# A change to a kernel

A Trainium2 kernel in Tile for eight cores. Each change is traced through the code before it is run; then its result is given, and at the end why.

## The inputs

From the reference program:

~~~python
kernel_name = 'mk_xattn_ffn_d1_seqx_r4_7cc1a6'
~~~

The reference program's inputs, by name, type and shape, before any split over the cores:

~~~text
x: bfloat16 [4, 1024, 256]
ctx_1024: bfloat16 [4, 77, 256]
L0_xattn_w_q: bfloat16 [256, 256]
L0_xattn_b_q: bfloat16 [256]
L0_xattn_w_kv: bfloat16 [512, 256]
L0_xattn_b_kv: bfloat16 [512]
L0_xattn_w_out: bfloat16 [256, 256]
L0_xattn_b_out: bfloat16 [256]
L0_ffn_wg: bfloat16 [256, 8]
L0_ffn_fc1_w: bfloat16 [8, 1024, 256]
L0_ffn_fc1_b: bfloat16 [8, 1024]
L0_ffn_fc2_w: bfloat16 [8, 1024, 256]
L0_ffn_fc2_b: bfloat16 [8, 256]
L0_ffn_ln_gamma: bfloat16 [256]
L0_ffn_ln_beta: bfloat16 [256]
~~~

## The kernel

This version passes the check below.

~~~python
import contextlib
import numpy as np
import ml_dtypes
import concourse.bass as bass
import concourse.tile as tile
from concourse import mybir
from concourse.libnrt import PhysicalAddress, get_dma_mask_from_physical, logical_to_physical_core_id
F32 = mybir.dt.float32
BF16 = mybir.dt.bfloat16
F16 = mybir.dt.float16
I32 = mybir.dt.int32
U32 = mybir.dt.uint32
AX = mybir.AxisListType
OP = mybir.AluOpType
ACTF = mybir.ActivationFunctionType
ET = mybir.EngineType
P = 128
D = 256
T = 4
NTOK = 512
NH = 16
HD = 16
NK = 77
E = 8
HF = 1024
HC = 8
CAP = 1280.0
NSLOT = 1024
EPS_LN = 1e-5
EPS_GATE = 1.1920929e-07
GROUP = [list(range(8))]
def input_shard_spec():
    return {
        "x": (("core_a", "core_b"), "hbm", None),
        "ctx_1024": (("core_a", "core_b"), None, None),
        "L0_ffn_fc1_w": (("core_a", "core_b", "hbm"), None, None),
    }
NG = 3
GH = [6, 6, 4]
GW = 512
CH = [(g, j, min(P, GH[g] * NK - j * P), 6 * g + ([0, 1, 3, 4] if g < 2 else [0, 1, 1])[j])
      for g in range(NG) for j in range(4 if g < 2 else 3)]
NC = len(CH)
def _const(nc, name, arr, dt):
    np_dt = {BF16: ml_dtypes.bfloat16, F32: np.float32, F16: np.float16}[dt]
    return nc.inline_tensor(np.ascontiguousarray(arr).astype(np_dt), name=name)
def kernel(tc, ins, outs):
    with contextlib.ExitStack() as st:
        _kernel(tc, ins, outs, st)
def _kernel(tc, ins, outs, st):
    nc = tc.nc
    x, ctx = ins["x"], ins["ctx_1024"]
    out = outs[0]
    def nosync(a, b):
        tc.add_manual_dep(a.ins, b.ins.name, mybir.DependencyInfo(mybir.DependencyClass.NoSync, mybir.DependencyReason.DATA), reason="order")
    def sync(a, b):
        tc.add_manual_dep(a.ins, b.ins.name, mybir.DependencyInfo(mybir.DependencyClass.Sync, mybir.DependencyReason.DATA), reason="order")
    ar = np.arange(P)
    blk = (ar[:, None] // HD == np.arange(6)[None, :]).astype(np.float32)
    up = (ar[:, None] < ar[None, :]).astype(np.float32)
    lo = (ar[:, None] > ar[None, :]).astype(np.float32)
    vm = np.zeros((P, NC, 3), np.float32)
    for n, (gi, j, r, h0) in enumerate(CH):
        for q in range(r):
            vm[q, n, 6 * gi + (j * P + q) // NK - h0] = 1.0
    vm2 = vm.reshape(P, -1)
    bfc = np.concatenate([np.eye(P), blk, up, lo, np.ones((P, P)), vm2], axis=1)
    c_bf = _const(nc, "c_bf", bfc, BF16)
    NBF = bfc.shape[1]
    selst = np.zeros((32, NG, GW), np.float32)
    for gi in range(NG):
        for q in range(GH[gi] * NK):
            selst[q // NK, gi, q] = -1.0
    c_sel = _const(nc, "c_sel", selst, BF16)
    c_io = _const(nc, "c_io", np.broadcast_to(np.arange(1, NSLOT + 1)[None, :], (P, NSLOT)), F16)
    scanpat = np.tile(np.array([0, 1, 1, 1.0]), 16)
    f32c = np.concatenate([np.broadcast_to(np.concatenate([np.arange(8), np.ones(32), scanpat])[None, :], (P, 104)),
                           np.arange(8)[None, :] * P + ar[:, None]], axis=1)
    c_f32 = _const(nc, "c_f32", f32c, F32)
    pref = (np.arange(8)[None, :] < np.arange(8)[:, None]).astype(np.float32)
    c_pref = _const(nc, "c_pref", pref, F32)
    cp = st.enter_context(tc.sbuf_pool(name="cp", bufs=1))
    wp = st.enter_context(tc.sbuf_pool(name="wp", bufs=1))
    sp = st.enter_context(tc.sbuf_pool(name="sp", bufs=1))
    front = contextlib.ExitStack()
    psa = front.enter_context(tc.psum_pool(name="psa", bufs=2))
    def pt_(tag, shape, dt=F32, name="t"):
        return psa.tile(shape, dt, tag=tag, name=name, bufs={"pa": 2, "pp": 3, "po": 1, "pt": 2}[tag])
    st.enter_context(tc.manual_schedule(engines={ET.PE, ET.Activation, ET.DVE, ET.Pool}))
    x_sb = sp.tile([P, T, D], BF16, name="x_sb")
    xv = x[0].rearrange("(p t) d -> p t d", t=T)
    idt = cp.tile([P, P + 6], BF16, name="idt")
    ident, blkm = idt[:, 0:P], idt[:, P:P + 6]
    nc.sync.dma_start(out=x_sb[:, 0:2], in_=xv[:, 0:2])
    nc.scalar.dma_start(out=x_sb[:, 2:4], in_=xv[:, 2:4])
    nc.scalar.dma_start(out=idt[:], in_=c_bf[:, 0:P + 6])
    ctx_sb = sp.tile([NK, D], BF16, name="ctx_sb")
    nc.scalar.dma_start(out=ctx_sb[:], in_=ctx[0])
    wkv_n = wp.tile([P, 4, D], BF16, name="wkv_n")
    nc.sync.dma_start(out=wkv_n[:], in_=ins["L0_xattn_w_kv"].rearrange("(c p) i -> p c i", p=P))
    wq_n = wp.tile([P, 2, D], BF16, name="wq_n")
    nc.sync.dma_start(out=wq_n[:], in_=ins["L0_xattn_w_q"].rearrange("(c p) i -> p c i", p=P))
    w1_n = wp.tile([P, HC, D], BF16, name="w1_n", tag="w1y")
    nc.sync.dma_start(out=w1_n[:], in_=ins["L0_ffn_fc1_w"][0].rearrange("(p c) d -> p c d", c=HC))
    kc = cp.tile([P, NBF - P - 6], BF16, name="kc")
    nc.sync.dma_start(out=kc[:], in_=c_bf[:, P + 6:])
    upm, lom, ones = (kc[:, i * P:(i + 1) * P] for i in range(3))
    vmask = kc[:, 3 * P:].rearrange("p (j h) -> p j h", h=3)
    wo_n = wp.tile([P, 2, D], BF16, name="wo_n")
    nc.sync.dma_start(out=wo_n[:], in_=ins["L0_xattn_w_out"].rearrange("(c p) i -> p c i", p=P))
    zero = cp.tile([P, 512], BF16, name="zero")
    nc.vector.memset(zero[:], 0.0)
    eps = cp.tile([P, 1], F32, name="eps")
    nc.vector.memset(eps[:], EPS_LN)
    brow = cp.tile([3, D], BF16, name="brow")
    bkv = ins["L0_xattn_b_kv"].rearrange("(h two d) -> two h d", two=2, d=HD)
    nc.gpsimd.dma_start(out=brow[0:1, :], in_=ins["L0_xattn_b_q"][None, :])
    nc.gpsimd.dma_start(out=brow[1:2, :].rearrange("p (h d) -> p h d", d=HD), in_=bkv[0][None])
    nc.gpsimd.dma_start(out=brow[2:3, :], in_=ins["L0_xattn_b_out"][None, :])
    pads = cp.tile([P, 2, D], BF16, name="pads")
    kbd = sp.tile([P, NG, GW], BF16, name="kbd")
    for gi in range(NG):
        nc.vector.memset(kbd[0:96, gi, GH[gi] * NK:], 0.0)
    nc.vector.memset(kbd[64:96, 2, :], 0.0)
    mpads = [sp.tile([P, NG, P], BF16, name="mpad%d" % i) for i in range(2)]
    qT = sp.tile([P, NG, NTOK], BF16, name="qT")
    nc.vector.memset(qT[64:96, 2], 0.0)
    nc.vector.memset(qT[96:128], 0.0)
    wqT = wp.tile([P, 2, 320], BF16, name="wqT")
    nc.gpsimd.memset(pads[:], 0.0)
    nc.gpsimd.memset(wqT[:, :, 256:], 0.0)
    wg_sb = cp.tile([P, 2, E], BF16, name="wg_sb")
    nc.gpsimd.dma_start(out=wg_sb[:], in_=ins["L0_ffn_wg"].rearrange("(c p) e -> p c e", p=P))
    nc.gpsimd.dma_start(out=pads[0:1, 0, :].rearrange("p (h d) -> p h d", d=HD), in_=bkv[1][None])
    nc.gpsimd.dma_start(out=pads[0:1, 1, :], in_=ins["L0_xattn_b_out"][None, :])
    for i in range(2):
        nc.gpsimd.memset(mpads[i][:], 0.0)
    nc.sync.dma_start(out=kbd[96:128], in_=c_sel[:, :, :])
    fcol = cp.tile([P, f32c.shape[1]], F32, name="fcol")
    nc.sync.dma_start(out=fcol[:], in_=c_f32[:, :])
    iota_e, ones32, scanp, slotidx = fcol[:, 0:8], fcol[:, 8:40], fcol[:, 40:104], fcol[:, 104:112]
    iota = cp.tile([P, NSLOT], F16, name="iota")
    nc.sync.dma_start(out=iota[:], in_=c_io[:, :])
    b1_bf = cp.tile([P, E, HC], BF16, name="b1_bf")
    rows = cp.tile([8, D], BF16, name="rows")
    prow = cp.tile([1, 8], F32, name="prow")
    ga_bc = cp.tile([P, D], BF16, name="ga_bc")
    be_bc = cp.tile([P, D], BF16, name="be_bc")
    w2 = wp.tile([P, E, HC, D], BF16, name="w2")
    w2_loads = [nc.sync.dma_start(out=w2[:, e], in_=ins["L0_ffn_fc2_w"][e].rearrange("(p c) d -> p c d", c=HC)) for e in range(E)]
    act_set = nc.scalar.preload_act_table_set("natural_log_exp_and_others")
    def warm(n):
        z = pt_("pa", [P, 512], name="warm")
        for _ in range(n):
            nc.tensor.matmul(z[:], zero[:, 0:P], zero[:], start=True, stop=True)
    st1 = sp.tile([P, T, 6], F32, name="st1")
    mv1 = sp.tile([P, T, 2], F32, name="mv1")
    rs1 = sp.tile([P, T], F32, name="rs1")
    nb1 = sp.tile([P, T], F32, name="nb1")
    xh1 = sp.tile([P, T, D], BF16, name="xh1")
    xh1T = sp.tile([P, 2, T, P], BF16, name="xh1T")
    wkvT = wp.tile([P, 2, 2 * D], BF16, name="wkvT")
    woT = wp.tile([P, 2, 2, P], BF16, name="woT")
    ctxT = sp.tile([P, 2, 9, NK], BF16, name="ctxT")
    xT = sp.tile([P, 2, T, P], BF16, name="xT")
    bcol = cp.tile([P, 16], F32, name="bcol")
    bqk = cp.tile([P, NG, 3], F32, name="bqk")
    bob = cp.tile([P, 2], BF16, name="bob")
    warm(8)
    for h in range(2):
        for t in (2 * h, 2 * h + 1):
            nc.vector.bn_stats(st1[:, t, :], x_sb[:, t, :])
        for t in (2 * h, 2 * h + 1):
            nc.vector.bn_aggr(mv1[:, t, :], st1[:, t, :])
        ts = slice(2 * h, 2 * h + 2)
        nc.scalar.activation(rs1[:, ts], mv1[:, ts, 1], ACTF.Ln, bias=eps[:])
        nc.scalar.activation(rs1[:, ts], rs1[:, ts], ACTF.Exp, scale=-0.5)
    def norm1(t):
        nc.vector.tensor_scalar(xh1[:, t, :], x_sb[:, t, :], mv1[:, t, 0:1], rs1[:, t:t + 1], OP.subtract, OP.mult)
    def x1T(h):
        xp = pt_("pa", [P, 2, 2, P], BF16, name="xTp")
        for c in range(2):
            for t in range(2):
                nc.tensor.transpose(xp[:, c, t, :], xh1[:, 2 * h + t, c * P:(c + 1) * P], ident)
        return xp
    cTp = pt_("pp", [P, 2, P], BF16, name="cTp")
    for c in range(2):
        nc.tensor.transpose(cTp[:, c, 0:NK], ctx_sb[:, c * P:(c + 1) * P], ident[0:NK, 0:NK])
    norm1(0)
    norm1(1)
    nc.vector.tensor_copy(ctxT[:, :, 0, :], cTp[:, :, 0:NK])
    wkvp = pt_("pt", [P, 2, 4, P], BF16, name="wkvp")
    for ci in range(2):
        for co in range(4):
            nc.tensor.transpose(wkvp[:, ci, co, :], wkv_n[:, co, ci * P:(ci + 1) * P], ident)
    wkvs = wkvp[:].rearrange("p i a o -> p i (a o)").rearrange("p i (h two d) -> p two i h d", two=2, d=HD)
    wkvd = wkvT[:].rearrange("p i (two h d) -> p two i h d", two=2, d=HD)
    nc.scalar.copy(wkvd[:, 0], wkvs[:, 0])
    norm1(2)
    norm1(3)
    wqp = pt_("pp", [P, 2, 2, P], BF16, name="wqp")
    for ci in range(2):
        for co in range(2):
            nc.tensor.transpose(wqp[:, ci, co, :], wq_n[:, co, ci * P:(ci + 1) * P], ident)
    xp0 = x1T(0)
    nc.scalar.copy(wqT[:, :, 0:256], wqp[:].rearrange("p i a o -> p i (a o)"))
    pb = pt_("pt", [P, 20], BF16, name="pb")
    for gi in range(NG):
        w = 16 * GH[gi]
        nc.tensor.transpose(pb[0:w, 4 * gi:4 * gi + 3], brow[:, 96 * gi:96 * gi + w], ident[0:3, 0:3])
    for c in range(2):
        nc.tensor.transpose(pb[:, 12 + 4 * c:15 + 4 * c], brow[:, c * P:(c + 1) * P], ident[0:3, 0:3])
    xp1 = x1T(1)
    nc.vector.tensor_copy(xh1T[:, :, 0:2], xp0[:])
    nc.vector.tensor_copy(bqk[0:96, 0:2], pb[0:96, 0:8].rearrange("p (g k) -> p g k", k=4)[:, :, 0:3])
    nc.vector.tensor_copy(bqk[0:64, 2], pb[0:64, 8:11])
    nc.scalar.copy(xh1T[:, :, 2:4], xp1[:])
    pk = pt_("po", [P, NG, NK], name="pk")
    for gi in range(NG):
        w = P if gi < 2 else 64
        for ci in range(2):
            nc.tensor.matmul(pk[0:w, gi], wkvT[:, ci, 96 * gi:96 * gi + w], ctxT[:, ci, 0, :], start=(ci == 0), stop=(ci == 1))
    kT = sp.tile([P, NG, NK], BF16, name="kT")
    def kbias(gi):
        w = 16 * GH[gi]
        nc.vector.tensor_scalar(kT[0:w, gi], pk[0:w, gi], bqk[0:w, gi, 1:2], None, OP.add)
    def kb(eng, gi):
        w, n = 16 * GH[gi], GH[gi]
        eng.tensor_tensor(kbd[0:w, gi, 0:n * NK].rearrange("p (h k) -> p h k", k=NK), kT[0:w, gi, None, :].to_broadcast([w, n, NK]),
                          blkm[0:w, 0:n, None].to_broadcast([w, n, NK]), OP.mult)
    kbias(0)
    kbias(2)
    kb(nc.gpsimd, 2)
    kb(nc.vector, 0)
    kbias(1)
    kb(nc.gpsimd, 1)
    for c in range(2):
        nc.gpsimd.tensor_copy(ctxT[:, c, 1:9, :], ctxT[:, c, 0:1, :].to_broadcast([P, 8, NK]))
    def q_mm(h, gi):
        w = 16 * GH[gi]
        ts = slice(2 * h * P, 2 * (h + 1) * P)
        pq = pt_("pp", [P, 2 * P], name="pq")
        for ci in range(2):
            nc.tensor.matmul(pq[:], wqT[:, ci, 96 * gi:96 * gi + P], xh1T[:, ci].rearrange("p t q -> p (t q)")[:, ts], start=(ci == 0), stop=(ci == 1))
        nc.scalar.activation(qT[0:w, gi, ts], pq[0:w], ACTF.Identity, bias=bqk[0:w, gi, 0:1])
    GO = [0, 2, 1]
    for gi in GO:
        q_mm(0, gi)
    nc.vector.tensor_copy(bob[:], pb[:, 14:19:4])
    w1_all = wp.tile([P, E, 2, HC, P], BF16, name="w1_all")
    w1t = wp.tile([P, 2, HC, P], BF16, name="w1t")
    wt = {}
    def w1_T(c):
        wt[c] = pt_("pt", [P, HC, P], BF16, name="w1p")
        for hc in range(HC):
            nc.tensor.transpose(wt[c][:, hc, :], w1_n[:, hc, c * P:(c + 1) * P], ident)
    def w1_c(c, h):
        if c == 0:
            nc.scalar.copy(w1t[:, c, 4 * h:4 * h + 4], wt[c][:, 4 * h:4 * h + 4])
        else:
            nc.vector.tensor_copy(w1t[:, c], wt[c][:])
    def w1_send():
        with tc.collective(replica_groups=GROUP, shared_outs=[w1_all[:]], sems=1) as cc:
            (recv,) = cc.sems
            inc = cc.remote_dma_broadcast_einops(
                w1_all[:].rearrange("p e c h q -> p e (c h q)"), w1t[:].rearrange("p c h q -> p (c h q)"),
                remote_sem=recv, repeat="R p f -> S p R f")
            cc.wait_inc(recv, inc, acquire=[w1_all[:]])
    pa, pp = {}, {}
    def R_mm(t, gi):
        n = GH[gi]
        pa[t, gi] = pt_("pa", [P, 6, NK], name="pa")
        nc.tensor.matmul(pa[t, gi][:, 0:n, :], qT[:, gi, t * P:(t + 1) * P], kbd[:, gi, 0:n * NK], start=True, stop=True)
    def R_red(t, gi):
        n = GH[gi]
        nc.vector.tensor_reduce(mpads[t % 2][:, gi, 96:96 + n], pa[t, gi][:, 0:n, :], AX.X, OP.max)
    def R(t, *gis):
        for gi in gis:
            R_mm(t, gi)
            R_red(t, gi)
    def max_T(t):
        pm = pt_("pt", [P, NG, P], BF16, name="pm")
        for gi in range(NG):
            nc.tensor.transpose(pm[:, gi, :], mpads[t % 2][:, gi, :], ident)
        return nc.scalar.copy(qT[96:128, :, t * P:(t + 1) * P], pm[96:128])
    pT = sp.tile([P, NC, NTOK], BF16, name="pT", tag="big")
    def s_mm(t, gi):
        pp[t, gi] = pt_("pp", [P, 4, P], name="pp")
        for j in range(4 if gi < 2 else 3):
            nc.tensor.matmul(pp[t, gi][:, j, :], kbd[:, gi, j * P:(j + 1) * P], qT[:, gi, t * P:(t + 1) * P], start=True, stop=True)
    def s_exp(t, gi):
        m = 4 if gi < 2 else 3
        return nc.scalar.activation(pT[:, 4 * gi:4 * gi + m, t * P:(t + 1) * P], pp[t, gi][:, 0:m], ACTF.Exp, scale=0.25)
    vst = sp.tile([P, NC, 3, HD + 1], BF16, name="vst")
    vfirst = sp.tile([P, NH, HD + 1], BF16, name="vfirst")
    ctx9 = ctxT[:].rearrange("p c r k -> p c (r k)")
    def vstack(lo_, hi_):
        pv = pt_("pt", [P, 8, 3, HD], name="pv")
        for n in range(lo_, hi_):
            gi, j, r, h0 = CH[n]
            h = h0 * HD
            for ci in range(2):
                nc.tensor.matmul(pv[:, n - lo_], ctx9[:, ci, j * P:(j + 1) * P], wkvT[:, ci, D + h:D + h + 3 * HD], start=(ci == 0), stop=False)
            nc.tensor.matmul(pv[:, n - lo_], ones, pads[:, 0, h:h + 3 * HD], start=False, stop=True)
        nc.vector.tensor_tensor(vst[:, lo_:hi_, :, 0:HD], pv[:, 0:hi_ - lo_], vmask[:, lo_:hi_, :, None].to_broadcast([P, hi_ - lo_, 3, HD]), OP.mult)
        if lo_ == 0:
            nc.vector.tensor_copy(vfirst[:, 0:3, 0:HD], vst[:, 0, :, 0:HD])
    wgc = cp.tile([P, 2, E], BF16, name="wgc")
    wog = cp.tile([P, 2, E], BF16, name="wog")
    bog = cp.tile([P, E], BF16, name="bog")
    def router_prep():
        pw = pt_("pt", [P, E], name="pw")
        for c in range(2):
            nc.tensor.matmul(pw[:], ones, wg_sb[:, c, :], start=(c == 0), stop=(c == 1))
        mw = sp.tile([P, E], F32, name="mw")
        nc.vector.tensor_scalar(mw[:], pw[:], 1.0 / D, None, OP.mult)
        nc.vector.tensor_tensor(wgc[:], wg_sb[:], mw[:, None, :].to_broadcast([P, 2, E]), OP.subtract)
    def router_prep2():
        po_ = pt_("pt", [P, 3, E], name="pwo")
        for ci in range(2):
            for c in range(2):
                nc.tensor.matmul(po_[:, ci, :], wo_n[:, c, ci * P:(ci + 1) * P], wgc[:, c, :], start=(c == 0), stop=(c == 1))
        for c in range(2):
            nc.tensor.matmul(po_[0:1, 2, :], bob[:, c:c + 1], wgc[:, c, :], start=(c == 0), stop=(c == 1))
        nc.vector.tensor_copy(wog[:], po_[:, 0:2, :])
        nc.vector.tensor_copy(bog[0:1, :], po_[0:1, 2, :])
    def x_T():
        xq = pt_("pt", [P, 2, T, P], BF16, name="xTp2")
        for c in range(2):
            for t in range(T):
                nc.tensor.transpose(xq[:, c, t, :], x_sb[:, t, c * P:(c + 1) * P], ident)
        nc.vector.tensor_copy(xT[:], xq[:])
    def wo_T():
        wt = pt_("pt", [P, 2, 2, P], BF16, name="wop")
        for ci in range(2):
            for co in range(2):
                nc.tensor.transpose(wt[:, ci, co, :], wo_n[:, co, ci * P:(ci + 1) * P], ident)
        nc.vector.tensor_copy(woT[:], wt[:])
    def rows_T():
        pr = pt_("pt", [P, 16], BF16, name="pr")
        for c in range(2):
            nc.tensor.transpose(pr[:, 8 * c:8 + 8 * c], rows[:, c * P:(c + 1) * P], ident[0:8, 0:8])
        nc.vector.tensor_copy(bcol[:], pr[:])
    x1 = sp.tile([P, T, D], F32, name="x1")
    xh = sp.tile([P, T, D], BF16, name="xh")
    st2 = sp.tile([P, T, 6], F32, name="st2")
    mv2 = sp.tile([P, T, 2], F32, name="mv2")
    rs2 = sp.tile([P, T], F32, name="rs2")
    top = sp.tile([P, T, 8], F32, name="top")
    idx = sp.tile([P, T, 8], U32, name="idx")
    val, vT, pvt, px, po = {}, {}, {}, {}, {}
    def pv_mm(t):
        tok = slice(t * P, (t + 1) * P)
        po[t] = pt_("po", [P, NH, HD + 1], name="po")
        for n, (gi, j, r, h0) in enumerate(CH):
            if n == 0:
                nc.tensor.matmul(po[t][:], pT[:, 0, tok], vfirst[:], start=True, stop=False)
            else:
                nc.tensor.matmul(po[t][:, h0:h0 + 3, :], pT[:, n, tok], vst[:, n], start=False, stop=(n == NC - 1))
    def normv(t):
        rec = sp.tile([P, NH], F32, name="rec", bufs=2)
        nc.vector.reciprocal(rec[:], po[t][:, :, HD])
        val[t] = sp.tile([P, NH, HD], BF16, name="val", bufs=3)
        nc.vector.tensor_tensor(val[t][:], po[t][:, :, 0:HD], rec[:, :, None].to_broadcast([P, NH, HD]), OP.mult)
    def val_T(t):
        pvt[t] = pt_("pt", [P, 2, P], BF16, name="pvt")
        vflat = val[t][:].rearrange("p h d -> p (h d)")
        for c in range(2):
            nc.tensor.transpose(pvt[t][:, c, :], vflat[:, c * P:(c + 1) * P], ident)
    def vT_c(t):
        vT[t] = sp.tile([P, 2, P], BF16, name="vT", bufs=4)
        return nc.scalar.copy(vT[t][:], pvt[t][:])
    def logits(t):
        if t == 0:
            px["l"] = pt_("pt", [P, T, E], name="pl")
        pl = px["l"][:, t]
        for c in range(2):
            nc.tensor.matmul(pl, vT[t][:, c, :], wog[:, c, :], start=(c == 0), stop=False)
        for c in range(2):
            nc.tensor.matmul(pl, xT[:, c, t, :], wgc[:, c, :], start=False, stop=False)
        nc.tensor.matmul(pl, ones, bog[:], start=False, stop=True)
    def proj(t):
        o = pt_("pa", [P, D], name="px")
        px[t] = o
        for c in range(2):
            nc.tensor.matmul(o[:], vT[t][:, c, :], woT[:, c].rearrange("p co o -> p (co o)"), start=(c == 0), stop=False)
        nc.tensor.matmul(o[:], ident, x_sb[:, t, :], start=False, stop=False)
        nc.tensor.matmul(o[:], ones, pads[:, 1, :], start=False, stop=True)
    def x1_c(t):
        nc.scalar.copy(x1[:, t, :], px[t][:])
    def top2(t):
        pl = px["l"][:, t]
        nc.vector.max(top[:, t, :], pl)
        nc.vector.max_index(idx[:, t, :], top[:, t, :], pl)
    def stats(t):
        nc.vector.bn_stats(st2[:, t, :], x1[:, t, :])
        nc.vector.bn_aggr(mv2[:, t, :], st2[:, t, :])
    def rstd2(lo_, hi_):
        ts = slice(lo_, hi_)
        nc.scalar.activation(rs2[:, ts], mv2[:, ts, 1], ACTF.Ln, bias=eps[:])
        nc.scalar.activation(rs2[:, ts], rs2[:, ts], ACTF.Exp, scale=-0.5)
    x1b = sp.tile([P, T, D], F32, name="x1b")
    inc = sp.tile([P, 1 + E * T], BF16, name="inc")
    xgT = sp.tile([P, 2, NSLOT + 512], BF16, name="xgT")
    ye = [sp.tile([P, 2, 512], BF16, name="ye%d" % i) for i in range(2)]
    b1c = cp.tile([P, E, HC], F32, name="b1c")
    one1 = cp.tile([1, P], F32, name="one1")
    g = nc.gpsimd
    g.memset(vfirst[:], 0.0)
    g.tensor_copy(vst[:, :, :, HD], vmask)
    g.tensor_copy(vfirst[:, 0:3, HD], vmask[:, 0, :])
    g.memset(bog[:], 0.0)
    g.memset(inc[:, 0:1], 0.0)
    g.memset(one1[:], 1.0)
    g.dma_start(out=rows[:], in_=ins["L0_ffn_fc2_b"][:, :])
    g.dma_start(out=b1_bf[:], in_=ins["L0_ffn_fc1_b"].rearrange("e (p c) -> p e c", c=HC))
    g.dma_start(out=be_bc[:], in_=ins["L0_ffn_ln_beta"][None, :].to_broadcast([P, D]))
    g.dma_start(out=ga_bc[:], in_=ins["L0_ffn_ln_gamma"][None, :].to_broadcast([P, D]))
    pid = g.partition_id()
    g.dma_start(out=prow[:], in_=c_pref[bass.ds(pid, 1), :])
    nc.scalar.copy(wkvd[:, 1], wkvs[:, 1])
    R(0, 0, 2)
    for gi in GO:
        q_mm(1, gi)
    R(0, 1)
    w1_T(0)
    w1_c(0, 0)
    R_mm(1, 0)
    max_T(0)
    w1_c(0, 1)
    R_red(1, 0)
    R(1, 2, 1)
    for gi in range(NG):
        s_mm(0, gi)
    R(2, 0, 2)
    s_exp(0, 0)
    max_T(1)
    s_exp(0, 1)
    s_exp(0, 2)
    R(2, 1)
    vstack(0, 6)
    vstack(6, NC)
    R_mm(3, 0)
    R_mm(3, 2)
    s_mm(1, 0)
    max_T(2)
    R_red(3, 0)
    R_red(3, 2)
    s_mm(1, 1)
    s_mm(1, 2)
    for gi in range(NG):
        s_exp(1, gi)
    R(3, 1)
    pv_mm(0)
    normv(0)
    max_T(3)
    for gi in range(NG):
        s_mm(2, gi)
    w1_T(1)
    w1_c(1, 0)
    w1_send()
    pv_mm(1)
    normv(1)
    router_prep()
    val_T(0)
    s_exp(2, 0)
    hold = vT_c(0)
    for d in w2_loads[5:]:
        sync(d, hold)
    s_exp(2, 1)
    s_exp(2, 2)
    x_T()
    s_mm(3, 0)
    wo_T()
    router_prep2()
    s_mm(3, 1)
    s_mm(3, 2)
    s_exp(3, 0)
    val_T(1)
    vT_c(1)
    s_exp(3, 1)
    s_exp(3, 2)
    pv_mm(2)
    normv(2)
    val_T(2)
    vT_c(2)
    logits(0)
    top2(0)
    logits(1)
    top2(1)
    pv_mm(3)
    normv(3)
    proj(0)
    x1_c(0)
    logits(2)
    top2(2)
    val_T(3)
    vT_c(3)
    stats(0)
    logits(3)
    top2(3)
    proj(1)
    x1_c(1)
    proj(2)
    x1_c(2)
    proj(3)
    x1_c(3)
    rows_T()
    for b in (xgT[:, :, NSLOT:], ye[0][:], ye[1][:]):
        g.memset(b, 0.0)
    g.tensor_copy(b1c[:], b1_bf[:])
    warm(2)
    front.close()
    ps = st.enter_context(tc.psum_pool(name="ps", bufs=4))
    def b1(shape, dt=F32, name="b1t"):
        return ps.tile(shape, dt, tag="b1", name=name, bufs=4)
    def b2(shape, dt=F32, name="b2t"):
        return ps.tile(shape, dt, tag="b2", name=name, bufs=2)
    nb2 = sp.tile([P, T], F32, name="nb2")
    mk = sp.tile([P, 2, E, T], BF16, name="mk")
    nc.vector.tensor_tensor(mk[:], idx[:, :, 0:2].rearrange("p t k -> p k t")[:, :, None, :].to_broadcast([P, 2, E, T]),
                            iota_e[:, None, :, None].to_broadcast([P, 2, E, T]), OP.is_equal)
    anyf = sp.tile([P, E, T], F32, name="anyf")
    nc.vector.tensor_tensor(anyf[:], mk[:, 0], mk[:, 1], OP.add)
    nc.vector.tensor_tensor_scan(inc[:, 1:], ones32, anyf[:].rearrange("p e t -> p (e t)"), 0.0, OP.mult, OP.add)
    pc = b1([P, 17], name="pc")
    X = inc[:, 0:33:4]
    nc.tensor.matmul(pc[:, 0:8], lom, X[:, 0:8], start=True, stop=False)
    nc.tensor.matmul(pc[:, 0:8], upm, X[:, 1:9], start=False, stop=True)
    nc.tensor.matmul(pc[:, 8:17], ones, X, start=True, stop=True)
    incl = sp.tile([P, 2, E, T], BF16, name="incl")
    nc.vector.tensor_tensor_scan(incl[:].rearrange("p k e t -> p (k e t)"), scanp, mk[:].rearrange("p k e t -> p (k e t)"),
                                 0.0, OP.mult, OP.add)
    pcc = b1([P, 32], name="pcc")
    nc.tensor.matmul(pcc[:, 0:16], upm, incl[:, :, :, T - 1], start=True, stop=True)
    nc.tensor.matmul(pcc[:, 16:32], ones, incl[:, :, :, T - 1], start=True, stop=True)
    wz = b1([P, 512], name="warm")
    for _ in range(6):
        nc.tensor.matmul(wz[:], zero[:, 0:P], zero[:], start=True, stop=True)
    stats(1)
    rstd2(0, 2)
    def xhat(t):
        if t < 2:
            g.tensor_scalar(xh[:, t, :], x1[:, t, :], mv2[:, t, 0:1], rs2[:, t:t + 1], OP.subtract, OP.mult)
        else:
            nc.scalar.activation(xh[:, t, :], x1[:, t, :], ACTF.Identity, bias=nb2[:, t:t + 1], scale=rs2[:, t:t + 1])
    xhat(1)
    xhat(0)
    pos = sp.tile([P, E, T], F32, name="pos")
    nc.vector.tensor_tensor(pos[:], pc[:, 0:8, None].to_broadcast([P, E, T]), inc[:, 1:].rearrange("p (e t) -> p e t", t=T), OP.add)
    slm = sp.tile([P, 2, E, T], F32, name="slm")
    nc.vector.tensor_tensor(slm[:], mk[:], pos[:, None, :, :].to_broadcast([P, 2, E, T]), OP.mult)
    slot = sp.tile([P, 2, T], F32, name="slot")
    nc.vector.tensor_reduce(slot[:], slm[:].rearrange("p k e t -> p k t e"), AX.X, OP.add)
    nsum = sp.tile([P, T], F32, name="nsum")
    half2 = sp.tile([P, T], F32, name="half2")
    nc.vector.scalar_tensor_tensor(nsum[:], slot[:, 0], -1.0, slot[:, 1], OP.mult, OP.subtract)
    nc.vector.tensor_tensor(half2[:], slot[:, 0], slot[:, 1], OP.max)
    nc.vector.scalar_tensor_tensor(half2[:], half2[:], 2.0, nsum[:], OP.mult, OP.add)
    S = sp.tile([P, T, NSLOT], BF16, name="S")
    engs = {nc.tensor: ET.PE, nc.scalar: ET.Activation, nc.vector: ET.DVE}
    meti = sp.tile([P, 16], I32, name="meti")
    offs_f = sp.tile([P, 9], F32, name="offs_f")
    nf = sp.tile([P, 8], F32, name="nf")
    moves = {}
    def load_widths(eng):
        _, n = nc.values_load_multi_w_load_instructions(
            meti[0:1, 8:16], engines=[engs[eng]], min_val=1, max_val=NTOK,
            skip_runtime_bounds_check_because="each of 512 tokens picks an expert at most once")
        for e in range(E):
            moves[eng, e] = eng.move_shape([eng.shape_register(e)], [[(1, n[e])]])
    dd = {}
    def dist(t):
        dd[t] = sp.tile([P, NSLOT], F16, name="dd", bufs=2)
        if t in (0, 3):
            nc.scalar.activation(dd[t][:], iota[:], ACTF.Abs, bias=nsum[:, t:t + 1], scale=2.0)
        else:
            nc.vector.tensor_scalar(dd[t][:], iota[:], 2.0, nsum[:, t:t + 1], OP.mult, OP.add)
            du = dd[t][:].bitcast(mybir.dt.uint16)
            nc.vector.tensor_scalar(du, du, 0x7FFF, None, OP.bitwise_and)
    def pick(t):
        nc.vector.tensor_scalar(S[:, t, :], dd[t][:], half2[:, t:t + 1], None, OP.is_equal)
    pg = [b2([P, 2, 512], name="pg") for half in range(2)]
    def gather(t, first, last):
        for half in range(2):
            for c in range(2):
                nc.tensor.matmul(pg[half][:, c, :], xh[:, t, c * P:(c + 1) * P], S[:, t, half * 512:(half + 1) * 512],
                                 start=first, stop=last)
    dist(0)
    dist(1)
    pick(1)
    stats(2)
    stats(3)
    rstd2(2, 4)
    g.tensor_tensor(nb2[:, 2:4], mv2[:, 2:4, 0], rs2[:, 2:4], OP.mult)
    g.tensor_scalar(nb2[:, 2:4], nb2[:, 2:4], -1.0, None, OP.mult)
    pick(0)
    dist(3)
    dist(2)
    xhat(2)
    xhat(3)
    pick(2)
    mine = sp.tile([1, 16], F32, name="mine")
    every = sp.tile([1, 8, 16], F32, name="every")
    cum = sp.tile([P, 16], F32, name="cum")
    def counts():
        nc.vector.tensor_copy(cum[:], pcc[:, 0:16])
        nc.vector.tensor_copy(mine[:], pcc[0:1, 16:32])
        with tc.collective(replica_groups=GROUP, shared_outs=[every[:]], sems=1) as cc:
            (recv,) = cc.sems
            inc_ = cc.remote_dma_broadcast_einops(every[:], mine[:], remote_sem=recv, repeat="R p f -> S p R f")
            cc.wait_inc(recv, inc_, acquire=[every[:]])
    ex = sp.tile([P, T, 8], F32, name="ex")
    nc.vector.tensor_tensor(ex[:], top[:], top[:, :, 0:1].to_broadcast([P, T, 8]), OP.subtract)
    pick(3)
    nc.vector.tensor_tensor(ex[:], ex[:], rs2[:, :, None].to_broadcast([P, T, 8]), OP.mult)
    nc.scalar.activation(ex[:], ex[:], ACTF.Exp)
    silu_set = nc.scalar.preload_act_table_set("silu_and_others")
    nc.vector.tensor_copy(offs_f[:], pc[:, 8:17])
    nc.vector.tensor_tensor(nf[:], offs_f[:, 1:9], offs_f[:, 0:8], OP.subtract)
    nc.vector.tensor_copy(meti[:, 0:8], offs_f[:, 0:8])
    nc.vector.tensor_scalar(meti[:, 8:16], nf[:], 1.0, None, OP.max)
    counts()
    _, offs = nc.values_load_multi_w_load_instructions(
        meti[0:1, 0:8], engines=[ET.DVE], min_val=0, max_val=NSLOT,
        skip_runtime_bounds_check_because="an exclusive count of 1024 picks")
    load_widths(nc.vector)
    load_widths(nc.scalar)
    gather(1, True, False)
    gather(0, False, False)
    gather(2, False, False)
    gather(3, False, True)
    load_widths(nc.tensor)
    gate = sp.tile([P, 2, T], F32, name="gate")
    def gates_local():
        esum = sp.tile([P, T, 1], F32, name="esum")
        nc.vector.tensor_reduce(esum[:], ex[:], AX.X, OP.add)
        nc.vector.reciprocal(esum[:], esum[:])
        sc2 = sp.tile([P, T, 2], F32, name="sc2")
        nc.vector.tensor_tensor(sc2[:], ex[:, :, 0:2], esum[:].to_broadcast([P, T, 2]), OP.mult)
        gs = sp.tile([P, T], F32, name="gs")
        nc.vector.tensor_reduce(gs[:], sc2[:], AX.X, OP.add)
        nc.vector.tensor_scalar(gs[:], gs[:], EPS_GATE, None, OP.max)
        nc.vector.reciprocal(gs[:], gs[:])
        nc.vector.tensor_tensor(gate[:], sc2[:].rearrange("p t k -> p k t"), gs[:, None, :].to_broadcast([P, 2, T]), OP.mult)
    for t in range(T):
        g.tensor_tensor(x1b[:, t, :], x1[:, t, :], be_bc[:], OP.add)
    for half in range(2):
        hs = slice(half * 512, half * 512 + 512)
        nc.vector.tensor_copy(xgT[:, 0, hs], pg[half][:, 0])
        nc.scalar.copy(xgT[:, 1, hs], pg[half][:, 1])
    gslot = sp.tile([P, 8], F32, name="gslot")
    adj = sp.tile([1, 3, 16], F32, name="adj")
    gd = sp.tile([P, E, T], BF16, name="gd")
    se = sp.tile([P, 8, 8], F32, name="se")
    gx = {}
    def gates_a():
        evw = sp.tile([1, 8, 16], F32, name="evw")
        ev = nc.vector.tensor_tensor(evw[:], every[:], prow[:, :, None].to_broadcast([1, 8, 16]), OP.mult)
        nosync(ev, staged[1])
        nc.vector.tensor_reduce(adj[:, 0, :], evw[:].rearrange("p r f -> p f r"), AX.X, OP.add)
        nc.vector.tensor_reduce(adj[:, 1, :], every[:].rearrange("p r f -> p f r"), AX.X, OP.add)
        nc.vector.tensor_copy(adj[:, 2, 0:8], adj[:, 0, 0:8])
        nc.vector.tensor_tensor(adj[:, 2, 8:16], adj[:, 0, 8:16], adj[:, 1, 0:8], OP.add)
        ge = sp.tile([P, 8, 9], F32, name="ge")
        nc.vector.tensor_tensor(ge[:], slotidx[:, :, None].to_broadcast([P, 8, 9]), offs_f[:, None, :].to_broadcast([P, 8, 9]), OP.is_ge)
        nc.vector.tensor_tensor(se[:], ge[:, :, 0:8], ge[:, :, 1:9], OP.subtract)
    def gates_b():
        gx["p"] = b1([P, 16], name="pad_")
        nc.tensor.matmul(gx["p"][:], one1[:], adj[:, 2, :], start=True, stop=True)
    def gates_c():
        thr = sp.tile([P, 16], F32, name="thr")
        nc.vector.scalar_tensor_tensor(thr[:], gx["p"][:], -1.0, cum[:], OP.add, OP.add)
        gl = sp.tile([P, 16, T], F32, name="gl")
        mkf = mk[:].rearrange("p k e t -> p (k e) t")
        nc.vector.tensor_tensor(gl[:], incl[:].rearrange("p k e t -> p (k e) t"), thr[:, :, None].to_broadcast([P, 16, T]), OP.add)
        nc.vector.tensor_tensor(gl[:], gl[:], mkf, OP.mult)
        loc = sp.tile([P, 2, T], F32, name="loc")
        nc.vector.tensor_reduce(loc[:], gl[:].rearrange("p (k e) t -> p k t e", k=2), AX.X, OP.add)
        nc.vector.scalar_tensor_tensor(gate[:], loc[:], CAP, gate[:], OP.is_lt, OP.mult)
        gd2 = sp.tile([P, 2, E, T], F32, name="gd2")
        nc.vector.tensor_tensor(gd2[:], mk[:], gate[:, :, None, :].to_broadcast([P, 2, E, T]), OP.mult)
        nc.vector.tensor_tensor(gd[:], gd2[:, 0], gd2[:, 1], OP.add)
    def gates_d():
        pgs = b1([P, 8, E], name="pgs")
        for j in range(8):
            for t in range(T):
                nc.tensor.matmul(pgs[:, j, :], S[:, t, j * P:(j + 1) * P], gd[:, :, t], start=(t == 0), stop=(t == T - 1))
        nc.vector.tensor_tensor(se[:], pgs[:], se[:], OP.mult)
        nc.vector.tensor_reduce(gslot[:], se[:], AX.X, OP.add)
    ST = sp.tile([P, HC, NTOK], BF16, name="ST")
    def sgt(j):
        pst = b1([P, T, P], BF16, name="pst")
        for t in range(T):
            nc.tensor.transpose(pst[:, t, :], S[:, t, j * P:(j + 1) * P], ident)
        nc.vector.tensor_copy(ST[:, j, :], pst[:].rearrange("p t q -> p (t q)"))
    yT = sp.tile([P, 2, NSLOT + 512], BF16, name="yT")
    xge = [sp.tile([P, 2, 512], BF16, name="xge%d" % i) for i in range(2)]
    hT = [sp.tile([P, HC, 512], BF16, name="hT%d" % i) for i in range(2)]
    allo = sp.tile([P, T, 8, D], BF16, name="allo", tag="big")
    last_silu = []
    def shaped(eng, ap, e):
        return ap.shape_from_register(eng.shape_register(e))
    staged = {}
    def stage(e):
        staged[e] = nc.vector.tensor_copy(xge[e % 2][:], xgT[:, :, bass.ds(offs[e], 512)])
    def fc1_pair(e, k):
        src = xgT if e == 0 else xge[e % 2]
        ph = b2([P, 2, 512], name="ph")
        for i in range(2):
            for c in range(2):
                m = nc.tensor.matmul(shaped(nc.tensor, ph[:, i, :], e), w1_all[:, e, c, 2 * k + i, :], shaped(nc.tensor, src[:, c, 0:512], e),
                                     start=(c == 0), stop=(c == 1))
                nosync(m, moves[nc.tensor, e])
        for i in range(2):
            hc = 2 * k + i
            a = nc.scalar.activation(shaped(nc.scalar, hT[e % 2][:, hc, :], e), shaped(nc.scalar, ph[:, i, :], e), ACTF.Silu,
                                     bias=b1c[:, e, hc:hc + 1])
            nosync(a, moves[nc.scalar, e])
            nosync(a, silu_set)
            last_silu[:] = [a]
    def fc2_pair(e, k, py):
        for c2 in range(2):
            for hc in (2 * k, 2 * k + 1):
                m = nc.tensor.matmul(shaped(nc.tensor, py[c2][:], e), w2[:, e, hc, c2 * P:(c2 + 1) * P],
                                     shaped(nc.tensor, hT[e % 2][:, hc, :], e), start=(hc == 0), stop=(hc == HC - 1))
                nosync(m, moves[nc.tensor, e])
    def evac(e, py):
        for c2 in range(2):
            bias = bcol[:, 8 * c2 + e:8 * c2 + e + 1]
            v = nc.vector.tensor_scalar(shaped(nc.vector, ye[e % 2][:, c2, :], e), shaped(nc.vector, py[c2][:], e), bias, None, OP.add)
            nosync(v, moves[nc.vector, e])
        if e == E - 1:
            for c2 in range(2):
                nc.vector.tensor_copy(yT[:, c2, bass.ds(offs[e], 512)], ye[e % 2][:, c2, :])
        else:
            nc.vector.tensor_copy(yT[:, :, bass.ds(offs[e], 512)], ye[e % 2][:])
    def new_py():
        return [b1([P, 512], name="py") for _ in range(2)]
    extra = {0: [gates_a, lambda: sgt(0)], 1: [gates_b, lambda: sgt(1), lambda: sgt(2)], 2: [gates_c, lambda: sgt(3)], 3: [gates_d, lambda: sgt(4)],
             4: [lambda: sgt(5), lambda: sgt(6)], 5: [lambda: sgt(7)], 6: []}
    stage(1)
    stage(2)
    gates_local()
    for k in range(4):
        fc1_pair(0, k)
    for e in range(E - 1):
        py = new_py()
        last = e + 1 == E - 1
        if last:
            py7 = new_py()
            fc1_pair(7, 0)
            fc2_pair(6, 0, py)
            fc2_pair(6, 1, py)
            fc1_pair(7, 1)
            fc2_pair(6, 2, py)
            fc2_pair(6, 3, py)
            fc2_pair(7, 0, py7)
            fc1_pair(7, 2)
            fc2_pair(7, 1, py7)
            fc1_pair(7, 3)
            fc2_pair(7, 2, py7)
        else:
            for k in range(4):
                fc1_pair(e + 1, k)
                fc2_pair(e, k, py)
        if e + 3 < E:
            stage(e + 3)
        evac(e, py)
        for f in extra[e]:
            f()
    fc2_pair(E - 1, 3, py7)
    tl = nc.scalar.preload_act_table_set("natural_log_exp_and_others")
    nosync(tl, last_silu[0])
    evac(E - 1, py7)
    y = wp.tile([P, HC, D], BF16, name="y", tag="w1y")
    for q in range(4):
        pyt = b1([P, 2, D], BF16, name="pyt")
        for j in range(2):
            for c in range(2):
                nc.tensor.transpose(pyt[:, j, c * P:(c + 1) * P], yT[:, c, (q * 2 + j) * P:(q * 2 + j + 1) * P], ident)
        for j in range(2):
            jj = q * 2 + j
            if jj % 2 == 0 or jj == 7:
                nc.vector.tensor_scalar(y[:, jj, :], pyt[:, j, :], gslot[:, jj:jj + 1], None, OP.mult)
            else:
                nc.scalar.mul(y[:, jj, :], pyt[:, j, :], gslot[:, jj:jj + 1])
    st3 = sp.tile([P, T, 6], F32, name="st3")
    mv3 = sp.tile([P, T, 2], F32, name="mv3")
    rs3 = sp.tile([P, T], F32, name="rs3")
    fin = sp.tile([P, T, D], BF16, name="fin")
    ov = out.rearrange("b s d -> (b s) d").rearrange("(r p t) d -> p r t d", r=8, t=T)
    pcb, tms = {}, {}
    def comb(t):
        pcb[t] = b1([P, D], name="pcb")
        for j in range(HC):
            nc.tensor.matmul(pcb[t][:], ST[:, j, t * P:(t + 1) * P], y[:, j, :], start=(j == 0), stop=False)
        nc.tensor.matmul(pcb[t][:], ident, xh[:, t, :], start=False, stop=True)
        nc.vector.bn_stats(st3[:, t, :], pcb[t][:])
        nc.vector.bn_aggr(mv3[:, t, :], st3[:, t, :])
        tl2 = nc.scalar.activation(rs3[:, t:t + 1], mv3[:, t, 1:2], ACTF.Ln, bias=eps[:])
        nosync(tl2, tl)
        nc.scalar.activation(rs3[:, t:t + 1], rs3[:, t:t + 1], ACTF.Exp, scale=-0.5)
        tms[t] = sp.tile([P, D], F32, name="tm", bufs=2)
        nc.vector.scalar_tensor_tensor(tms[t][:], pcb[t][:], mv3[:, t, 0:1], ga_bc[:], OP.subtract, OP.mult)
    for t in range(T):
        comb(t)
        nc.vector.scalar_tensor_tensor(fin[:, t, :], tms[t][:], rs3[:, t:t + 1], x1b[:, t, :], OP.mult, OP.add)
    with tc.collective(replica_groups=GROUP, shared_outs=[allo[:]], sems=T) as cc:
        for arm in tc.SwitchCoreId([ET.Pool, ET.SP], n=512):
            me = arm.logical % 8
            ph_ = [logical_to_physical_core_id(arm.logical - me + r, arm.node_id_4, trn_type="TRN2") for r in range(8)]
            pa = PhysicalAddress.from_phys(ph_[0], node_id=arm.node_id_4)
            masks = [get_dma_mask_from_physical(p_, ph_[0]) for p_ in ph_]
            for t in range(T):
                cc.remote_dma(allo[:, t, me, :], fin[:, t, :], remote_sem=cc.sems[t], pid=pa.pnc, routing_id=pa.rid,
                              dma_engine_mask=masks[me])
            if me == 0:
                for t in range(T):
                    cc.wait_inc(cc.sems[t], sum(bin(m).count("1") for m in masks), acquire=[allo[:, t]])
                for t in range(T):
                    nc.sync.dma_start(out=ov[:, :, t], in_=allo[:, t])
~~~

## The check

Each version is built for the chip and then run in the instruction-level simulator with its race detector on. The run must end, and the outputs must be finite and agree with the reference within bounds. A version can fail by a data race, a semaphore race, a deadlock, NaN or inf, wrong values, a read of memory that it has not written, or a refusal by the build. The simulator fills memory that was never written with NaN and refuses most reads of bytes that still belong to an earlier tile. Tile gives a tile its slot at its first write; tiles of one tag take their slots in the order in which the code first writes them, while other ready work may be reordered; a deadlock over slots is found when the kernel is built.

## Change 1, to the kernel above

~~~diff
--- before.py
+++ after.py
@@ -251,7 +251,7 @@
     w1t = wp.tile([P, 2, HC, P], BF16, name="w1t")
     wt = {}
     def w1_T(c):
-        wt[c] = pt_("pt", [P, HC, P], BF16, name="w1p")
+        wt[c] = pt_("pt" if c == 0 else "pa", [P, HC, P], BF16, name="w1p")
         for hc in range(HC):
             nc.tensor.transpose(wt[c][:, hc, :], w1_n[:, hc, c * P:(c + 1) * P], ident)
     def w1_c(c, h):
@@ -325,22 +325,22 @@
         nc.vector.tensor_copy(wog[:], po_[:, 0:2, :])
         nc.vector.tensor_copy(bog[0:1, :], po_[0:1, 2, :])
     def x_T():
-        xq = pt_("pt", [P, 2, T, P], BF16, name="xTp2")
+        xq = pt_("pa", [P, 2, T, P], BF16, name="xTp2")
         for c in range(2):
             for t in range(T):
                 nc.tensor.transpose(xq[:, c, t, :], x_sb[:, t, c * P:(c + 1) * P], ident)
         nc.vector.tensor_copy(xT[:], xq[:])
     def wo_T():
-        wt = pt_("pt", [P, 2, 2, P], BF16, name="wop")
+        wt = pt_("pa", [P, 2, 2, P], BF16, name="wop")
         for ci in range(2):
             for co in range(2):
                 nc.tensor.transpose(wt[:, ci, co, :], wo_n[:, co, ci * P:(ci + 1) * P], ident)
-        nc.vector.tensor_copy(woT[:], wt[:])
+        nc.scalar.copy(woT[:], wt[:])
     def rows_T():
         pr = pt_("pt", [P, 16], BF16, name="pr")
         for c in range(2):
             nc.tensor.transpose(pr[:, 8 * c:8 + 8 * c], rows[:, c * P:(c + 1) * P], ident[0:8, 0:8])
-        nc.vector.tensor_copy(bcol[:], pr[:])
+        nc.scalar.copy(bcol[:], pr[:])
     x1 = sp.tile([P, T, D], F32, name="x1")
     xh = sp.tile([P, T, D], BF16, name="xh")
     st2 = sp.tile([P, T, 6], F32, name="st2")
@@ -373,7 +373,8 @@
     def logits(t):
         if t == 0:
             px["l"] = pt_("pt", [P, T, E], name="pl")
-        pl = px["l"][:, t]
+        pl = pt_("po", [P, E], name="pl3")[:] if t == 3 else px["l"][:, t]
+        px["l", t] = pl
         for c in range(2):
             nc.tensor.matmul(pl, vT[t][:, c, :], wog[:, c, :], start=(c == 0), stop=False)
         for c in range(2):
@@ -389,7 +390,7 @@
     def x1_c(t):
         nc.scalar.copy(x1[:, t, :], px[t][:])
     def top2(t):
-        pl = px["l"][:, t]
+        pl = px["l", t]
         nc.vector.max(top[:, t, :], pl)
         nc.vector.max_index(idx[:, t, :], top[:, t, :], pl)
     def stats(t):
@@ -454,76 +455,57 @@
     pv_mm(0)
     normv(0)
     max_T(3)
-    for gi in range(NG):
-        s_mm(2, gi)
+    s_mm(2, 0)
+    pv_mm(1)
+    normv(1)
+    s_mm(2, 1)
+    s_mm(2, 2)
+    router_prep()
     w1_T(1)
     w1_c(1, 0)
     w1_send()
-    pv_mm(1)
-    normv(1)
-    router_prep()
+    for gi in range(NG):
+        s_exp(2, gi)
+    s_mm(3, 0)
+    s_mm(3, 1)
+    pv_mm(2)
+    normv(2)
+    s_mm(3, 2)
+    x_T()
+    for gi in range(NG):
+        s_exp(3, gi)
     val_T(0)
-    s_exp(2, 0)
     hold = vT_c(0)
     for d in w2_loads[5:]:
         sync(d, hold)
-    s_exp(2, 1)
-    s_exp(2, 2)
-    x_T()
-    s_mm(3, 0)
-    wo_T()
     router_prep2()
-    s_mm(3, 1)
-    s_mm(3, 2)
-    s_exp(3, 0)
     val_T(1)
     vT_c(1)
-    s_exp(3, 1)
-    s_exp(3, 2)
-    pv_mm(2)
-    normv(2)
+    wo_T()
+    pv_mm(3)
+    normv(3)
     val_T(2)
     vT_c(2)
-    logits(0)
-    top2(0)
-    logits(1)
-    top2(1)
-    pv_mm(3)
-    normv(3)
+    for t in range(3):
+        logits(t)
+    for t in range(3):
+        top2(t)
+    val_T(3)
+    vT_c(3)
+    logits(3)
+    top2(3)
     proj(0)
     x1_c(0)
-    logits(2)
-    top2(2)
-    val_T(3)
-    vT_c(3)
-    stats(0)
-    logits(3)
-    top2(3)
-    proj(1)
-    x1_c(1)
-    proj(2)
-    x1_c(2)
-    proj(3)
-    x1_c(3)
-    rows_T()
     for b in (xgT[:, :, NSLOT:], ye[0][:], ye[1][:]):
         g.memset(b, 0.0)
     g.tensor_copy(b1c[:], b1_bf[:])
-    warm(2)
-    front.close()
-    ps = st.enter_context(tc.psum_pool(name="ps", bufs=4))
-    def b1(shape, dt=F32, name="b1t"):
-        return ps.tile(shape, dt, tag="b1", name=name, bufs=4)
-    def b2(shape, dt=F32, name="b2t"):
-        return ps.tile(shape, dt, tag="b2", name=name, bufs=2)
-    nb2 = sp.tile([P, T], F32, name="nb2")
     mk = sp.tile([P, 2, E, T], BF16, name="mk")
     nc.vector.tensor_tensor(mk[:], idx[:, :, 0:2].rearrange("p t k -> p k t")[:, :, None, :].to_broadcast([P, 2, E, T]),
                             iota_e[:, None, :, None].to_broadcast([P, 2, E, T]), OP.is_equal)
     anyf = sp.tile([P, E, T], F32, name="anyf")
     nc.vector.tensor_tensor(anyf[:], mk[:, 0], mk[:, 1], OP.add)
     nc.vector.tensor_tensor_scan(inc[:, 1:], ones32, anyf[:].rearrange("p e t -> p (e t)"), 0.0, OP.mult, OP.add)
-    pc = b1([P, 17], name="pc")
+    pc = pt_("pt", [P, 17], name="pc")
     X = inc[:, 0:33:4]
     nc.tensor.matmul(pc[:, 0:8], lom, X[:, 0:8], start=True, stop=False)
     nc.tensor.matmul(pc[:, 0:8], upm, X[:, 1:9], start=False, stop=True)
@@ -531,36 +513,54 @@
     incl = sp.tile([P, 2, E, T], BF16, name="incl")
     nc.vector.tensor_tensor_scan(incl[:].rearrange("p k e t -> p (k e t)"), scanp, mk[:].rearrange("p k e t -> p (k e t)"),
                                  0.0, OP.mult, OP.add)
-    pcc = b1([P, 32], name="pcc")
+    pcc = pt_("pt", [P, 32], name="pcc")
     nc.tensor.matmul(pcc[:, 0:16], upm, incl[:, :, :, T - 1], start=True, stop=True)
     nc.tensor.matmul(pcc[:, 16:32], ones, incl[:, :, :, T - 1], start=True, stop=True)
-    wz = b1([P, 512], name="warm")
-    for _ in range(6):
-        nc.tensor.matmul(wz[:], zero[:, 0:P], zero[:], start=True, stop=True)
-    stats(1)
-    rstd2(0, 2)
+    proj(1)
+    x1_c(1)
+    nb2 = sp.tile([P, T], F32, name="nb2")
+    cum = sp.tile([P, 16], F32, name="cum")
+    mine = sp.tile([1, 16], F32, name="mine")
+    offs_f = sp.tile([P, 9], F32, name="offs_f")
+    stats(0)
+    proj(2)
+    x1_c(2)
+    proj(3)
+    x1_c(3)
+    rows_T()
     def xhat(t):
         if t < 2:
             g.tensor_scalar(xh[:, t, :], x1[:, t, :], mv2[:, t, 0:1], rs2[:, t:t + 1], OP.subtract, OP.mult)
         else:
             nc.scalar.activation(xh[:, t, :], x1[:, t, :], ACTF.Identity, bias=nb2[:, t:t + 1], scale=rs2[:, t:t + 1])
-    xhat(1)
-    xhat(0)
     pos = sp.tile([P, E, T], F32, name="pos")
     nc.vector.tensor_tensor(pos[:], pc[:, 0:8, None].to_broadcast([P, E, T]), inc[:, 1:].rearrange("p (e t) -> p e t", t=T), OP.add)
     slm = sp.tile([P, 2, E, T], F32, name="slm")
     nc.vector.tensor_tensor(slm[:], mk[:], pos[:, None, :, :].to_broadcast([P, 2, E, T]), OP.mult)
     slot = sp.tile([P, 2, T], F32, name="slot")
     nc.vector.tensor_reduce(slot[:], slm[:].rearrange("p k e t -> p k t e"), AX.X, OP.add)
+    nc.scalar.copy(offs_f[:], pc[:, 8:17])
+    nc.scalar.copy(cum[:], pcc[:, 0:16])
+    nc.scalar.copy(mine[:], pcc[0:1, 16:32])
+    stats(1)
+    rstd2(0, 2)
+    xhat(1)
+    xhat(0)
     nsum = sp.tile([P, T], F32, name="nsum")
     half2 = sp.tile([P, T], F32, name="half2")
     nc.vector.scalar_tensor_tensor(nsum[:], slot[:, 0], -1.0, slot[:, 1], OP.mult, OP.subtract)
     nc.vector.tensor_tensor(half2[:], slot[:, 0], slot[:, 1], OP.max)
     nc.vector.scalar_tensor_tensor(half2[:], half2[:], 2.0, nsum[:], OP.mult, OP.add)
+    warm(4)
+    front.close()
+    ps = st.enter_context(tc.psum_pool(name="ps", bufs=4))
+    def b1(shape, dt=F32, name="b1t"):
+        return ps.tile(shape, dt, tag="b1", name=name, bufs=4)
+    def b2(shape, dt=F32, name="b2t"):
+        return ps.tile(shape, dt, tag="b2", name=name, bufs=2)
     S = sp.tile([P, T, NSLOT], BF16, name="S")
     engs = {nc.tensor: ET.PE, nc.scalar: ET.Activation, nc.vector: ET.DVE}
     meti = sp.tile([P, 16], I32, name="meti")
-    offs_f = sp.tile([P, 9], F32, name="offs_f")
     nf = sp.tile([P, 8], F32, name="nf")
     moves = {}
     def load_widths(eng):
@@ -600,12 +600,8 @@
     xhat(2)
     xhat(3)
     pick(2)
-    mine = sp.tile([1, 16], F32, name="mine")
     every = sp.tile([1, 8, 16], F32, name="every")
-    cum = sp.tile([P, 16], F32, name="cum")
     def counts():
-        nc.vector.tensor_copy(cum[:], pcc[:, 0:16])
-        nc.vector.tensor_copy(mine[:], pcc[0:1, 16:32])
         with tc.collective(replica_groups=GROUP, shared_outs=[every[:]], sems=1) as cc:
             (recv,) = cc.sems
             inc_ = cc.remote_dma_broadcast_einops(every[:], mine[:], remote_sem=recv, repeat="R p f -> S p R f")
@@ -616,7 +612,6 @@
     nc.vector.tensor_tensor(ex[:], ex[:], rs2[:, :, None].to_broadcast([P, T, 8]), OP.mult)
     nc.scalar.activation(ex[:], ex[:], ACTF.Exp)
     silu_set = nc.scalar.preload_act_table_set("silu_and_others")
-    nc.vector.tensor_copy(offs_f[:], pc[:, 8:17])
     nc.vector.tensor_tensor(nf[:], offs_f[:, 1:9], offs_f[:, 0:8], OP.subtract)
     nc.vector.tensor_copy(meti[:, 0:8], offs_f[:, 0:8])
     nc.vector.tensor_scalar(meti[:, 8:16], nf[:], 1.0, None, OP.max)
~~~

### Trace

1. The hunks in order.
 - `w1_T`: w1p moves to tag "pa" for c == 1.
 - `x_T` and `wo_T`: tiles move from "pt" to "pa"; the woT copy moves from `nc.vector` to `nc.scalar`.
 - `rows_T`: still "pt"; the bcol copy moves from `nc.vector` to `nc.scalar`.
 - `logits`/`top2`: t == 3 gets its own tile pl3 under "po"; `px["l", t]` records the AP.
 - Main sequence: pv_mm, s_mm, s_exp, val_T, router_prep, proj and top2 are reordered. pc and pcc move from "b1" of ps to "pt" of psa. `front.close()` and the ps pool come later; the six wz matmuls go and `warm(2)` becomes `warm(4)`.
 - offs_f, cum and mine are allocated earlier and copied by `nc.scalar`; their DVE copies go from `counts` and from the tail.

2. Space and the bank budget. `bufs={"pa": 2, "pp": 3, "po": 1, "pt": 2}` makes 8 slots. The Trainium skill (PSUM page) gives 8 banks of 2 KiB per partition. w1p is 8·128·2 = 2048 bytes, xq is 2·4·128·2 = 2048, wop is 1024, pl3 is 32, pc is 68 and pcc is 128. All fit one bank. SBUF tiles are only moved, so no growth there.

3. Operands. ACT reading PSUM and writing SBUF is legal for woT, bcol, offs_f, cum and mine; `mine[:]` reads `pcc[0:1, 16:32]`, 16 values, matching [1, 16]. offs_f reads 9 columns of pc, matching [P, 9]. These close.

4. Tag "pa", two slots. R(3,1) is written and reduced before `pv_mm(0)`. Then come w1p(1), read by DVE in `w1_c(1, 0)`; xq, read by `nc.vector.tensor_copy(xT[:], xq[:])`; wop, read by `nc.scalar.copy(woT[:], wt[:])`; then px for proj(0). Each reader is written immediately after its transposes, and proj(0) is followed by `x1_c(0)`. proj(1), proj(2) and proj(3) each have their x1_c before the next proj. No reader stands behind a later write of the tag. Closed.

5. Tag "pp", three slots. s_mm(2,0..2) follow s_exp(1,*). s_exp(2,*) is written before s_mm(3,0), and s_mm(3,2) follows as the third. The row maxima in qT for t = 2 and t = 3 are written by `max_T(2)` and `max_T(3)`, both earlier. Closed.

6. Tag "po", one slot: pv_mm(0), normv(0), pv_mm(1), normv(1), pv_mm(2), normv(2), pv_mm(3), normv(3), then pl3. Each normv frees the slot before the next write, so pl3 follows normv(3). pv_mm(2) needs s_exp(2,*), which is earlier; pv_mm(3) needs s_exp(3,*), earlier too.

7. Is `val`, with `bufs=3`, overrun? val 0, 1 and 2 are written before val_T(0), which fills three slots. normv(3) needs val 0 freed, and `val_T(0)` is written on PE ahead of it. vT has four slots for four tiles. Closed.

8. New names and moved reads. wog and bog come from `router_prep2()`, before logits. xT comes from x_T, before logits. woT comes from wo_T, before proj(0). `px["l", t]` is set in `logits(t)` before `top2(t)`. The shared pl receives sequential groups for t = 0, 1, 2, each in its own 8 columns, and no group is left open at the next start. idx is complete after top2(3), ahead of mk. Closed.

9. Tag "pt", two slots, through the middle. pm3, pw, pvt0 (read by vT_c(0)), pwo (read by DVE), pvt1, pvt2, pl, pvt3. Before pl, pvt2 is freed by `vT_c(2)`. pl and pvt3 then hold two slots; `top2(0..2)` frees pl and `vT_c(3)` frees pvt3.

10. Next in "pt" come pc, taking one freed slot, and pcc, taking the other. The readers of pc are
 `nc.vector.tensor_tensor(pos[:], pc[:, 0:8, None]...` and `nc.scalar.copy(offs_f[:], pc[:, 8:17])`. The readers of pcc are `nc.scalar.copy(cum[:], pcc[:, 0:16])` and `nc.scalar.copy(mine[:], pcc[0:1, 16:32])`. So neither slot is free until ACT has run those copies.

11. The third tile, pr, is first written in `rows_T()`, called after `x1_c(3)` and before pos and the three scalar copies. Can pr get a slot? Both slots hold pc and pcc. The PE transposes into pr must wait for a release of pc (needs the offs_f copy on ACT) or of pcc (needs the cum and mine copies on ACT).

12. What does ACT hold ahead of those copies? In code order ACT has x1_c(1), x1_c(2), x1_c(3), then `nc.scalar.copy(bcol[:], pr[:])`, then the offs_f, cum and mine copies. The bcol copy reads pr, hence waits for the transposes of pr. The cycle is: pr transposes → release of pc or pcc → ACT copies of offs_f or of cum/mine → bcol copy ahead of them on ACT → pr transposes.

13. Could a scheduler lift the copies over the bcol copy? `st.enter_context(tc.manual_schedule(engines={ET.PE, ET.Activation, ET.DVE, ET.Pool}))` names Activation, so its order is taken to be the written one; the Trainium skill also gives ScalarE a strict FIFO queue, so the chip itself cannot bypass. The body of manual_schedule is not printed, and that is the one doubt. DVE is free to run pos, since pc is written before pr, but pos alone does not release pc.

14. Would the cycle have existed with the old engine? With bcol on DVE, the DVE copy of pr stood ahead of pos, while ACT was free to run offs_f, cum and mine; pcc would then be released and pr would proceed. The move of the bcol copy to `nc.scalar`, together with pc and pcc in "pt", closes the loop. Before the change pc and pcc were in "b1", and pr found the slots of pl and pvt3 free.

15. Remaining places. `warm(4)` uses "pa" after x1_c(3), which is fine. gather reads xh(1), xh(0) after `rstd2(0, 2)`; stats(0) and stats(1) precede that. `counts` sends mine, written by ACT earlier, with the dependency tracked. ps opens after the last use of psa tiles, pos and the copies included. No other fault is visible.

16. Weighing: the slot cycle over "pt" involves only instructions in fixed engine order, so it holds on every schedule that keeps that order, and it is met while the kernel is built, before any simulated value. The expected failure is a deadlock over the two "pt" slots, with pr waiting on pc and pcc. The only escape is a reordering of ACT work, which the manual schedule speaks against.

Verdict before the run: it deadlocks (chance of passing: 6 in 100).

### Result

The version deadlocked.

~~~text
concourse.bass_interp.DeadlockException: Deadlock detected!
Tile pr_709 (needed by I-710, InstMatmult from kernel.py::342) is waiting for a slot of tag 'pt' of pool 'psa' (bufs=2); all of that tag's slots are held by pc_676, pcc_682.
If the tiles on a line above must be live at the same time, raise bufs= for their tag or give some of them another tag.
Core 0, ins I-711, InstMatmult from kernel.py::342 deadlocked waiting for instruction I-710, InstMatmult from kernel.py::342 to start in instruction I-711
Core 0, ins I-712, InstTensorCopy from kernel.py::343 deadlocked waiting for instruction I-711, InstMatmult from kernel.py::342 to complete in instruction I-712
Core 0, ins I-712, InstTensorCopy from kernel.py::343 deadlocked waiting for instruction I-710, InstMatmult from kernel.py::342 to complete in instruction I-712
Core 0, ins I-719, InstTensorCopy from kernel.py::542 deadlocked waiting for instruction I-712, InstTensorCopy from kernel.py::343 to start in instruction I-719
Core 0, ins I-720, InstTensorCopy from kernel.py::543 deadlocked waiting for instruction I-719, InstTensorCopy from kernel.py::542 to start in instruction I-720
Core 0, ins I-721, InstTensorCopy from kernel.py::544 deadlocked waiting for instruction I-720, InstTensorCopy from kernel.py::543 to start in instruction I-721
Core 0, ins I-724, InstActivation from kernel.py::401 deadlocked waiting for instruction I-721, InstTensorCopy from kernel.py::544 to start in instruction I-724
Core 0, ins I-725, InstActivation from kernel.py::402 deadlocked waiting for instruction I-724, InstActivation from kernel.py::401 to complete in instruction I-725
Core 0, ins I-726, InstTensorScalarPtr from kernel.py::533 deadlocked waiting for instruction I-725, InstActivation from kernel.py::402 to complete in instruction I-726
Core 0, ins I-727, InstTensorScalarPtr from kernel.py::533 deadlocked waiting for instruction I-
~~~

## Trying a fix

Steps 10 to 12 found this: pr_709 waits at I-710 for the 'pt' slots of pc_676 and pcc_682; bcol copy I-712 stands before their ACT readers I-719, I-720 and I-721. Moving `rows_T()` behind these copies keeps the new engines and tags. The message is cut at I-727.

~~~diff
--- before.py
+++ after.py
@@ -528,5 +528,4 @@
     proj(3)
     x1_c(3)
-    rows_T()
     def xhat(t):
         if t < 2:
@@ -543,4 +542,5 @@
     nc.scalar.copy(cum[:], pcc[:, 0:16])
     nc.scalar.copy(mine[:], pcc[0:1, 16:32])
+    rows_T()
     stats(1)
     rstd2(0, 2)
~~~

The offs_f, cum and mine copies depend only on earlier matmuls, so ACT reaches them and releases pcc; pos on DVE also releases pc. The pr transposes then get a slot, and the bcol copy follows. No tile or byte is added, and bcol is first read in evac. The remaining risk is a fault in the reordered middle or at the pool change that this deadlock hid; none was found in the counts of 'pa', 'pp' and 'po'. Chance of passing: 88 in 100.

The patched version passed the check.

The run confirms that the new place of `rows_T()` removes the deadlock and that the deadlock hid no second fault that the check finds; the patched version was not run on a chip. The text before the run credits the release of pc to pos; pc is free only when both pos and the offs_f copy have read it. The patch cures the fault for the check. It keeps all of change 1's engines and tags, and gives up only the early place of pr's transposes and the bcol copy. Writing the three copies ahead of `rows_T()` where it stood would serve too, untested.

## Why change 1 failed

The rule that decides the case is that a new tile needs a free slot of its tag while ACT keeps its written order; both come from the message. Before change 1 these lines were protected: pc and pcc lay in "b1" of `ps`, so pr found "pt" slots whose readers were already written.

On a chip. The build stops while the instructions are being ordered, so no program exists and nothing reaches a chip.

The trace in hindsight. Step 12 decided it, with steps 10 and 11. The message prints the links of that cycle but one: that the three copies are reads of pc and pcc is seen in the code. Step 13 left one doubt, "The body of manual_schedule is not printed"; the message settles it, since I-719, I-720, I-721 and I-724 each wait for the ACT instruction before them to start: the written order was kept. Step 14's claim that with bcol on DVE the loop would be absent was not run. Step 15's "No other fault is visible" fits the patched version, which passes with only the place of `rows_T()` changed.

To carry over. When tiles move into a tag, or a read of one moves to another engine, on engines that keep the written order, check that the next tile of that tag can get a slot. It cannot if, for every slot, a use that must end before the slot is free waits, directly or through other instructions, for one that needs the new tile.
